# A change to a kernel

A Trainium2 kernel in raw Bass. Each change is traced through the code before it is run; then its result is given, and at the end why.

## The inputs

From the reference program:

~~~python
kernel_name = 'mk_seq_postln_d1_jaxref_r8_9eb48a'
~~~

The reference program's inputs, by name, type and shape:

~~~text
L0_attn_hidden_states: float32 [16, 256, 256]
L0_attn_qkv_w: float32 [6144, 256]
L0_attn_out_w: float32 [256, 2048]
L0_attn_gate_w: float32 [2048, 256]
L0_attn_norm_w: float32 [2048]
L0_ffn_gate_w: float32 [256, 64]
L0_ffn_bias: float32 [64]
L0_ffn_w_gate: float32 [64, 256, 96]
L0_ffn_w_up: float32 [64, 256, 96]
L0_ffn_w_down: float32 [64, 96, 256]
L0_ffn_ws_gate: float32 [256, 96]
L0_ffn_ws_up: float32 [256, 96]
L0_ffn_ws_down: float32 [96, 256]
~~~

## The kernel

This version passes the check below. Parts that the changes do not touch are left out, as marked.

~~~python
import concourse.bass as bass
from concourse import mybir
from contextlib import ExitStack
F32 = mybir.dt.float32
F16 = mybir.dt.float16
U32 = mybir.dt.uint32
ALU = mybir.AluOpType
ACT = mybir.ActivationFunctionType
P = 128
SEQS, T, HID = 16, 256, 256
TOK = SEQS * T
HEADS, HD = 32, 64
INNER = HEADS * HD
QH = 4
NQ = HEADS // QH
STEPS = SEQS * NQ
NT = T // P
NC = HID // P
QW, GW, OW = NC * 3 * 256, NC * 256, 2 * HID
PREP = QW + GW + OW
W_SCALE = 1024.0
EPS = 1e-5
EXP, TOPK, GROUPS, TOPG, FF = 64, 6, 8, 4, 96
CAP = 2 * ((2 * 128) * TOPK // EXP)
ROUTE_SCALE = 2.5
PAIRS = EXP // 2
ROW = HID + EXP
BANDS = 112
BAND = 64
# ... lines 30 to 39 left out
FACT = 4
UNIT_EARLY = 3
# ... lines 42 to 45 left out
PARTS = 4
# ... lines 47 to 51 left out
def parts_split(quad, part):
    before = sum(len(split_ranges(i)) + 1 for i in range(quad))
    return before + part * len(split_ranges(quad)) // PARTS + 1
def wait(eng, sem, value):
    if not (isinstance(value, int) and value <= 0):
        eng.wait_ge(sem, value)
def wait_apart(eng, passed, *waits):
    for sem, v in waits:
# ... lines 60 to 62 left out
    def __init__(self, eng, sem, before, passed=None):
        self.eng, self.sem, self.before, self.n, self.passed = eng, sem, before, 0, passed
# ... lines 65 to 71 left out
def block_kernel(nc, x, xT, wprep, normw, decay, eye, tri, w_router, bias2, w_shared, w_shared_down,
# ... lines 73 to 83 left out
    with ExitStack() as ctx:
        def sb(name, shape, dt=F32):
            return ctx.enter_context(nc.sbuf_tensor(f"sb_{name}", shape, dt))
        def sem(name):
            return ctx.enter_context(nc.semaphore(name))
# ... lines 89 to 92 left out
        D = sb("D", [P, NQ, QH * T])
        nw = sb("nw", [P, HEADS // 2])
        xs = sb("xs", [P, NC * T])
        xh = sb("xh", [P, 2 * NC * T], F16)
        xl = sb("xl", [P, 2 * NC * T], F16)
        xn = sb("xn", [P, NT, HID])
        q32 = sb("q32", [P, 2, T])
        k32 = sb("k32", [P, 2, T])
        qh = [sb(f"qh{i}", [P, 2, T], F16) for i in range(2)]
# ... lines 102 to 110 stand in the diff
        sq = sb("sq", [P, 2 * T])
        fold = sb("fold", [P, T])
        acc = sb("acc", [P, T])
# ... lines 114 to 120 left out
        rstd2 = sb("rstd2", [P, FIN])
        nmr = sb("nmr", [P, FACT, FIN])
# ... lines 123 to 140 stand in the diff
        scb = sb("scb", [P, NT, EXP])
        top = sb("top", [P, NT * GROUPS, 8])
        gs = sb("gs", [P, NT, 2 * GROUPS])
        g8 = sb("g8", [P, NT, 8])
        grep = sb("grep", [P, NT, 2 * GROUPS])
        uns = sb("uns", [P, NT, GROUPS])
        masked = sb("masked", [P, NT, EXP])
        t8 = sb("t8", [P, NT, 8])
        mrep = sb("mrep", [P, NT, EXP])
        mask = sb("mask", [P, NT, EXP], F16)
# ... lines 151 to 166 left out
        slotc = sb("slotc", [EXP, 3 + PAIRS + BAND])
        dummies = sb("dummies", [P, PAIRS])
# ... lines 169 to 175 left out
        flat = stage[:, :, :].rearrange("p s n -> p (s n)")
# ... lines 177 to 185 left out
        D1 = D[:, :, :].rearrange("p q n -> p (q n)")
        Wo32 = Wo[:, :, :, :].rearrange("p w q n -> p (w q n)").bitcast(F32)
        in_w, in_d = 8, NQ * QH * T // PAIR_W
        ring = [W32[:, r * PAIR_W:(r + 1) * PAIR_W] for r in range(in_w)]
        ring += [D1[:, r * PAIR_W:(r + 1) * PAIR_W] for r in range(in_d)]
        ring += [Wo32[:, r * PAIR_W:(r + 1) * PAIR_W] for r in range(RING - in_w - in_d)]
# ... lines 192 to 198 stand in the diff
        ue = [xh[:, :].bitcast(F32), xl[:, :].bitcast(F32), gt[0][:, :], gt[1][:, :]]
        late_sh = [y32[:, :], sq[:, :]] + [a[:, :, :].rearrange("p t n -> p (t n)") for a in (z, xn)]
        late_sh = [a.rearrange("p (k n) -> p k n", k=FIN) for a in late_sh]
        S1 = S[:, :, :].rearrange("p h n -> p (h n)")
# ... lines 203 to 205 left out
        pA, pB, pC, pO = [ctx.enter_context(nc.psum_tensor(n, [P, 512], F32)) for n in ("pA", "pB", "pC", "pO")]
        pS = ctx.enter_context(nc.psum_tensor("pS", [P, QH, 512], F32))
        pT, pH, pHT, pDn = [pA, pS[:, 0, :]], [pB, pS[:, 1, :]], [pC, pC], [pS[:, 2, :], pS[:, 3, :]]
        pGU, pUD = [pA, pS[:, 0, :]], [pS[:, 2, :], pS[:, 3, :]]
# ... lines 210 to 212 left out
        s_tri = sem("s_tri")
        s_nwin, s_nw = sem("s_nwin"), sem("s_nw")
# ... lines 215 to 221 stand in the diff
        s_x = sem("s_x")
        s_xn = sem("s_xn")
        s_q, s_k, s_v, s_g = sem("s_q"), sem("s_k"), sem("s_v"), sem("s_g")
        s_qe, s_ke, s_ve, s_ge = sem("s_qe"), sem("s_ke"), sem("s_ve"), sem("s_ge")
# ... lines 226 to 231 stand in the diff
        s_sq = sem("s_sq")
        s_fold, s_acc = sem("s_fold"), sem("s_acc")
        s_D = sem("s_D")
        s_ss, s_sse = sem("s_ss"), sem("s_sse")
# ... lines 236 to 239 left out
        s_x1 = sem("s_x1")
        s_T, s_x1T = sem("s_T"), sem("s_x1T")
        s_r, s_th = sem("s_r"), sem("s_th")
        s_route = sem("s_route")
        s_mask, s_w = sem("s_mask"), sem("s_w")
        s_wshh, s_wshl = sem("s_wshh"), sem("s_wshl")
        s_x1h, s_x1l = sem("s_x1h"), sem("s_x1l")
        s_x1s = sem("s_x1s")
# ... lines 248 to 252 left out
        s_cum, s_cume = sem("s_cum"), sem("s_cume")
# ... lines 254 to 268 left out
        s_fp = sem("s_fp")
        s_fadd, s_fst, s_fag = sem("s_fadd"), sem("s_fst"), sem("s_fag")
# ... lines 271 to 277 stand in the diff
            return not isinstance(g, int) or 0 <= g < STEPS
        def sequences(eng, step):
            for q in range(NQ):
                step(0, q)
            with eng.Fori(1, SEQS) as b:
                for q in range(NQ):
                    step(b, q)
            for q in range(NQ):
                step(SEQS, q)
        def behind(b):
            return not (isinstance(b, int) and b == 0)
        @block.sync
        def _(sp):
            def load_weights(Q):
                if Q >= 2:
# ... lines 293 to 299 stand in the diff
            sp.dma_start(nw[:, :], normw).then_inc(s_nwin, 16)
            sp.dma_start(stage[:, 0, PARTS * PART:PREP], wprep[0][:, PARTS * PART:PREP]).then_inc(s_stage[0], 16)
            load_weights(1)
# ... lines 303 to 310 stand in the diff
            for Q in range(3, NQ):
                load_weights(Q)
                load_decays(Q)
                if Q == NQ // 2:
                    for dst, src in small:
                        sp.dma_start(dst, src).then_inc(s_const, 16)
            sp.wait_ge(s_init, 1)
            sp.dma_start(sums[UNITS_AHEAD * T:TOK, :].rearrange("(p r) m -> p r m", p=P),
                         zeros[:, :].unsqueeze(1).broadcast_to([P, (TOK - UNITS_AHEAD * T) // P, HID])).then_inc(s_zero, 16)
            for i, done in enumerate((s_rows, s_x1r, s_x1s)):
                at = REGIONS * TOK + i * P
                sp.dma_start(sums[at:at + P, :], zeros[:, :]).then_inc(done, 16)
            def load_tokens(b):
                sp.wait_ge(s_z, b)
                sp.dma_start(xn[:, :, :], x_t[bass.ds(b - 1, 1)].rearrange("o p t n -> (o p) t n")).then_inc(s_xn, 16)
            def store_x1(b):
                sp.wait_ge(s_x1, b)
                sp.dma_start(x1_t[bass.ds(b - 1, 1)].rearrange("o p t n -> (o p) t n"), xr[:, :, 0:HID]).then_inc(s_x1r, 16)
            def store_split(b):
                sp.wait_ge(s_x1l, b)
                sp.dma_start(x1_split[bass.ds(b - 1, 1)].rearrange("o p n -> (o p) n"),
                             x1hl[:, :, :, :].rearrange("p w c n -> p (w c n)")).then_inc(s_x1s, 16)
            def store_rows(b):
                sp.wait_ge(s_w, b)
                sp.dma_start(rows_t[bass.ds(b - 1, 1)].rearrange("o p t n -> (o p) t n"), xr[:, :, :]).then_inc(s_rows, 16)
            with sp.Fori(1, SEQS) as b:
                sp.wait_ge(s_x, b + 1)
# ... lines 338 to 344 left out
            load_tokens(SEQS)
            def load_unit(j):
                sp.dma_start(units[j].rearrange("p w c n -> p (w c n)"), x1_split[j]).then_inc(s_un[j >= UNIT_EARLY], 16)
            def load_pair(p, r):
# ... lines 349 to 354 stand in the diff
            for j in range(UNIT_EARLY, SEQS - 1):
                load_unit(j)
            for r in range(in_w):
                load_pair(r, r)
            sp.wait_ge(s_Sm, 2 * STEPS)
# ... lines 360 to 363 left out
            sp.wait_ge(s_ids, 1)
            sp.dma_start(ids_t.rearrange("k e n -> (k e) n"), idss[:, 0:CAP]).then_inc(s_idr, 16)
            sp.wait_ge(s_idr, 16)
            sp.dma_start(same[BAND:BANDS, :, :], ids_t[:, 0, :].unsqueeze(0).broadcast_to([CAP, PAIRS, CAP])).then_inc(s_idb, 16)
            sp.wait_ge(s_D, STEPS)
            for p in range(FIRST_PAIRS, PAIRS):
                sp.wait_ge(s_md, p - FIRST_PAIRS + 1)
# ... lines 371 to 378 left out
        def _(pe):
            def group(dst, terms, **kw):
                for i, (a, m) in enumerate(terms):
                    last = nc.tensor.matmul(dst, a, m, start=(i == 0), stop=(i == len(terms) - 1), **kw)
                return last
# ... lines 384 to 420 left out
            def scores(q, h):
                pe.wait_ge(s_ql, h + 1)
                pe.wait_ge(s_kl, h + 1)
                wait(pe, s_Sm, 2 * h)
                i = q % 2
                products = [(kh[i], qh[i]), (kl[i], qh[i]), (kh[i], ql[i])]
                for u in range(2):
                    for k0, q0, at in ((0, 0, 0), (P, P, T)):
                        for n, (k, x_) in enumerate(products):
                            for e, (lo, hi) in enumerate(HALF):
                                last = nc.tensor.matmul(pS[:, 2 * u + e, at:at + T - q0], k[lo:hi, u, k0:k0 + P],
# ... lines 432 to 449 stand in the diff
                if q == 0:
                    pe.wait_ge(s_z, b + 1)
                for u in range(2):
                    for t in range(NT):
                        for n, (w, y) in enumerate(PASSES):
                            last = nc.tensor.matmul(
                                pO[:, t * HID:(t + 1) * HID], (yh, yl)[y][:, u * T + t * P:u * T + (t + 1) * P],
# ... lines 457 to 493 stand in the diff
                    pe.wait_ge(s_x1l, SEQS)
                if j < UNITS_AHEAD:
                    wait(pe, s_uact, j - 1)
# ... lines 497 to 505 left out
            def unit_down(j):
                pe.wait_ge(s_ush, j + 1)
                if j < UNITS_AHEAD:
                    wait(pe, s_uev, j - 1)
                for t in range(NT):
                    if j < UNITS_AHEAD:
                        last = group(pUD[j % 2][:, t * HID:(t + 1) * HID], [(us[0:FF, j % 2, t * P:(t + 1) * P], wsd[:, :])])
                    else:
                        last = group(pO[:, t * HID:(t + 1) * HID], [(us[0:FF, j % 2, t:T:FIN], wsd[:, :])])
                last.then_inc(s_udn, 1)
# ... lines 516 to 552 stand in the diff
                    pe.wait_ge(s_tri, 1)
            sequences(pe, step)
            pe.wait_ge(s_ids, 1)
            for dst, a in ((pC, bandg), (pO, bands)):
                last = nc.tensor.matmul(dst[0:BANDS, 0:PAIRS], a[:, :], pairof, start=True, stop=True)
            last.then_inc(s_idp, 1)
            for u in "g11 d10 d11".split():
# ... lines 560 to 563 left out
            def transpose_tokens(p):
                r = p % XRING
                wait(pe, s_xgT, p - 1)
# ... lines 567 to 619 left out
        def _(act):
# ... lines 621 to 640 left out
            def act_q(q, g):
                act.wait_ge(s_q, g + 1)
                wait(act, s_ql, g)
                wait(act, s_S, 2 * (g - 1))
                bank = pA[:, :].rearrange("p (u n) -> p u n", u=2)
                nc.scalar.activation(q32[:, :, :], bank, ACT.Silu, scale=1 / W_SCALE)
                nc.scalar.activation(qh[q % 2][:, :, :], bank, ACT.Silu, scale=1 / W_SCALE).then_inc(s_qe, 1)
            def act_k(q, g):
                act.wait_ge(s_k, g + 1)
                wait(act, s_kl, g)
                bank = pB[:, :].rearrange("p (u n) -> p u n", u=2)
                nc.scalar.activation(k32[:, :, :], bank, ACT.Silu, scale=1 / W_SCALE)
# ... lines 653 to 671 stand in the diff
                bank = pGU[j % 2] if j < UNITS_AHEAD else pO
                nc.scalar.activation(us[0:FF, j % 2, :], bank[0:FF, 0:T], ACT.Silu, scale=1 / W_SCALE)
                nc.scalar.activation(uu[0:FF, j % 2, :], bank[0:FF, T:2 * T], ACT.Copy, scale=1 / W_SCALE).then_inc(s_uact, 1)
            def unit_store(j):
                act.wait_ge(s_udn, j + 1)
                wait(act, s_ust[j % UEV], 16 * (j // UEV))
                nc.scalar.activation(ue[j % UEV], pUD[j % 2][:, :], ACT.Copy).then_inc(s_uev, 1)
                act.wait_ge(s_uev, j + 1)
                act.dma_start(shared_t[j], ue[j % UEV].rearrange("p (t n) -> p t n", t=NT)).then_inc(s_ust[j % UEV], 16)
            def unit_keep(j):
                act.wait_ge(s_udn, j + 1)
                nc.scalar.activation(late_sh[j - UNITS_AHEAD], pO[:, :].rearrange("p (k n) -> p k n", k=FIN),
# ... lines 684 to 703 stand in the diff
                if has(g):
# ... lines 705 to 725 stand in the diff
            nc.scalar.activation(xh[:, 0:NC * T], xs[:, :], ACT.Copy).then_inc(s_xh, 1)
            split_weights(0)
            sequences(act, step)
            for u in TAIL[NQ].split():
                unit(u)
            def evacuate(p):
                act.wait_ge(s_mT, p + 1)
                wait(act, s_mgu, p - 1)
                bank = pT[p % 2][:, :].rearrange("p (c n) -> p c n", c=4)
                nc.scalar.activation(xgT[:, p % 2, :, :], bank[:, 0:NC, 0:BANDS], ACT.Copy).then_inc(s_xgT, 1)
            def inner(p):
                act.wait_ge(s_mgu, p + 1)
                wait(act, s_mh, p - 1)
                nc.scalar.activation(mhs[:, p % 2, :], pH[p % 2][0:BANDS, 0:FF], ACT.Silu).then_inc(s_mhs, 1)
            def evacuate_inner(p):
                act.wait_ge(s_mht, p + 1)
                wait(act, s_md, p - 1)
# ... lines 743 to 755 left out
            for c in range(FINALS):
                act.wait_ge(s_nm, c + 1)
                for k in range(FIN):
                    last = nc.scalar.activation(fin[c][:, 1, k, :], fin[c][:, 0, k, :], ACT.Identity,
                                                scale=frs[:, c % FACT, k:k + 1], bias=nmr[:, c % FACT, k:k + 1])
# ... lines 761 to 764 left out
        def _(dve):
            def split_weights(Q, parts=range(PARTS + 1)):
                i = Q % 2
                for n, (a, z_) in enumerate(split_ranges(Q)):
                    if n not in parts:
                        continue
                    dve.wait_ge(s_wh, parts_split(Q, 0) + n)
                    nc.vector.scalar_tensor_tensor(Wv[:, 1, Q, a:z_], stage[:, i, a:z_], W_SCALE, Wv[:, 0, Q, a:z_],
                                                   ALU.mult, ALU.subtract).then_inc(s_wl, 1)
                if PARTS not in parts:
                    return
                dve.wait_ge(s_wh, parts_split(Q, PARTS))
                for u in range(2):
                    a = QW + GW + u * HID
                    cols = slice(u * HID, (u + 1) * HID)
                    last = nc.vector.scalar_tensor_tensor(Wo[:, 1, Q, cols], stage[:, i, a:a + HID],
                                                          nw[:, 2 * Q + u:2 * Q + u + 1], Wo[:, 0, Q, cols],
                                                          ALU.mult, ALU.subtract)
                last.then_inc(s_wl, 1)
            def gate(q, h):
                dve.wait_ge(s_C, h + 1)
                dve.wait_ge(s_ge, h + 1)
                nc.vector.scalar_tensor_tensor(y32[:, :], gt[q % 2][:, :], 1.0, pC[:, :], ALU.add, ALU.mult).then_inc(s_y, 1)
            def low_y(h):
                dve.wait_ge(s_yh, h + 1)
                nc.vector.tensor_tensor(yl[:, :], y32[:, :], yh[:, :], ALU.subtract).then_inc(s_yl, 1)
            def low_q(q, g):
                dve.wait_ge(s_qe, g + 1)
                nc.vector.tensor_tensor(ql[q % 2][:, :, :], q32[:, :, :], qh[q % 2][:, :, :], ALU.subtract).then_inc(s_ql, 1)
# ... lines 794 to 808 stand in the diff
                nc.vector.tensor_scalar(ssv[:, :], pC[:, 0:NT], f / INNER, f * EPS, ALU.mult, ALU.add).then_inc(s_sse, 1)
            def residual(b):
# ... lines 811 to 826 left out
            def normed(b):
                dve.wait_ge(s_rstd2, b)
                dve.wait_ge(s_rows, 16 * b)
                dve.wait_ge(s_x1r, 16 * b)
                for t in range(NT):
                    last = nc.vector.tensor_scalar(xr[:, t, 0:HID], z[:, t, :], mv[:, t, 0:1], rstd2[:, t:t + 1],
                                                   ALU.subtract, ALU.mult)
                last.then_inc(s_x1, 1)
            route = {}
            def route_scores(b):
                chain = route["chain"] = Chain(dve, s_route, ROUTE_LINKS * (b - 1), s_dve_passed)
                dve.wait_ge(s_th, b)
                chain.link(nc.vector.tensor_scalar(sc[:, :, :], th[:, :, :], 0.5, 0.5, ALU.mult, ALU.add))
                chain.link(nc.vector.tensor_tensor(scb[:, :, :], sc[:, :, :], b2[:, :, :], ALU.add))
                by_group = scb[:, :, :].rearrange("p t (g e) -> p (t g) e", g=GROUPS)
                for k in range(NT * GROUPS):
                    last = nc.vector.max(top[:, k, :], by_group[:, k, :])
                chain.link(last)
                best = top[:, :, :].rearrange("p (t g) e -> p t g e", t=NT)
                chain.link(nc.vector.tensor_tensor(gs[:, :, 0:GROUPS], best[:, :, :, 0], best[:, :, :, 1], ALU.add))
# ... lines 847 to 856 left out
            def route_experts(b):
                chain = route["chain"]
                out3 = [a[:, :, :].rearrange("p t (g e) -> p (t g) e", g=GROUPS) for a in (masked, scb)]
                dropped = uns[:, :, :].rearrange("p t g -> p (t g)").unsqueeze(2).broadcast_to([P, NT * GROUPS, EXP // GROUPS])
                chain.link(nc.vector.scalar_tensor_tensor(out3[0], dropped, NEG, out3[1], ALU.mult, ALU.add))
                for t in range(NT):
                    last = nc.vector.max(t8[:, t, :], masked[:, t, :])
                chain.link(last)
                chain.link(nc.vector.memset(t8[:, :, TOPK:8], NEG))
                for t in range(NT):
                    last = nc.vector.match_replace(mrep[:, t, :], t8[:, t, :], masked[:, t, :], NEG)
                chain.link(last)
                nc.vector.tensor_tensor(mask[:, :, :], mrep[:, :, :], masked[:, :, :], ALU.not_equal).then_inc(s_mask, 1)
            def route_weights(b):
                chain = route["chain"]
                dve.wait_ge(s_mask, b)
                for t in range(NT):
                    last = nc.vector.scalar_tensor_tensor(wsel[:, t, :], mask[:, t, :], 1.0, sc[:, t, :], ALU.mult, ALU.mult,
                                                          accum_out=wsum[:, t:t + 1])
                chain.link(last)
                chain.link(nc.vector.reciprocal(wrec[:, :], wsum[:, :]))
                for t in range(NT):
                    last = nc.vector.tensor_scalar(xr[:, t, HID:ROW], wsel[:, t, :], wrec[:, t:t + 1], ROUTE_SCALE,
                                                   ALU.mult, ALU.mult)
                last.then_inc(s_w, 1)
                assert chain.n == ROUTE_LINKS, chain.n
            def unit_product(j):
                dve.wait_ge(s_uact, j + 1)
                nc.vector.tensor_tensor(us[0:FF, j % 2, :], us[0:FF, j % 2, :], uu[0:FF, j % 2, :], ALU.mult).then_inc(s_ush, 1)
# ... lines 886 to 888 left out
            def running_counts(b):
                dve.wait_ge(s_cum, b)
                nc.vector.tensor_scalar(cumb[:, 0:T], pC[0:EXP, 0:T], carry[:, 0:1], None, ALU.add).then_inc(s_cume, 1)
            def search(b):
                wait_apart(dve, s_dve_passed, (s_cume, b))
                for k in range(0, CAP, 8):
                    nc.vector.max_index(found[:, k:k + 8], vals[:, k:k + 8], cumb[:, :])
            def fill_slots(b):
                chain = Chain(dve, s_find, FIND_LINKS * (b - 1), s_dve_passed)
                chain.link(nc.vector.tensor_copy(carry[:, :], cumb[:, T - 1:T]))
                chain.link(nc.vector.tensor_copy(foundf[:, :], found[:, :]))
                chain.link(nc.vector.tensor_scalar(pen[:, :], foundf[:, :], float(T), FAR, ALU.is_ge, ALU.mult))
                chain.link(nc.vector.scalar_tensor_tensor(cand[:, :], foundf[:, :], first[:, 0:1], pen[:, :], ALU.add, ALU.add))
                nc.vector.tensor_tensor(ids[:, 0:CAP], ids[:, 0:CAP], cand[:, :], ALU.min)
                chain.link(nc.vector.tensor_scalar(first[:, :], first[:, :], float(T), None, ALU.add))
                assert chain.n == FIND_LINKS, chain.n
            def step(b, q):
# ... lines 906 to 930 stand in the diff
                if has(g):
# ... lines 932 to 959 stand in the diff
            nc.vector.memset(z[:, :, :], 0.0).then_inc(s_z, 1)
            for a, value in ((ones[:, :], 1.0), (gs[:, :, :], NEG), (carry[:, :], 0.0), (first[:, :], 0.0),
# ... lines 962 to 964 left out
            nc.vector.tensor_tensor(xl[:, 0:NC * T], xs[:, :], xh[:, 0:NC * T], ALU.subtract).then_inc(s_x, 1)
            split_weights(0, range(PARTS))
            dve.wait_ge(s_nwin, 16)
            nc.vector.tensor_scalar(nw[:, :], nw[:, :], W_SCALE, None, ALU.mult).then_inc(s_nw, 1)
# ... lines 969 to 1012 left out
            for c in range(FINALS + 2):
# ... lines 1014 to 1026 left out
                if c >= 2:
                    i = (c - 2) % FACT
                    dve.wait_ge(s_frs, c - 1)
                    nc.vector.scalar_tensor_tensor(nmr[:, i, :], fmv[:, i, :, 0], -1.0, frs[:, i, :],
                                                   ALU.mult, ALU.mult).then_inc(s_nm, 1)
# ... lines 1032 to 1040 left out
        def _(pool):
            def split_tokens(b):
                at = (b % 2) * (NC * T)
                waits = [(s_xin, 16 * (b + 1))]
                if not (isinstance(b, int) and b < 2):
                    waits.append((s_g, NQ * (b - 1)))
                wait_apart(pool, s_pool_passed, *waits)
# ... lines 1048 to 1053 stand in the diff
                nc.gpsimd.tensor_tensor(fold[:, :], sq[:, 0:T], sq[:, T:2 * T], ALU.add).then_inc(s_fold, 1)
                if q == 0:
                    wait_apart(pool, s_pool_passed, (s_fold, h + 1), (s_ss, b))
                    nc.gpsimd.tensor_copy(acc[:, :], fold[:, :]).then_inc(s_acc, 1)
                else:
                    pool.wait_ge(s_fold, h + 1)
                    nc.gpsimd.tensor_tensor(acc[:, :], acc[:, :], fold[:, :], ALU.add).then_inc(s_acc, 1)
            def unit_product(j):
                pool.wait_ge(s_uact, j + 1)
                nc.gpsimd.tensor_tensor(us[0:FF, j % 2, :], us[0:FF, j % 2, :], uu[0:FF, j % 2, :], ALU.mult).then_inc(s_ush, 1)
# ... lines 1064 to 1084 stand in the diff
                    split_tokens(b + 1)
            nc.gpsimd.memset(mhalf[:, :], -0.5).then_inc(s_mhalf, 1)
            nc.gpsimd.iota(vals[:, :], [[1, CAP]], base=1, channel_multiplier=0, allow_small_or_imprecise_dtypes=True).then_inc(s_mhalf, 1)
            sequences(pool, step)
            def gather(p):
                r = p % XRING
                wait(pool, s_mh, p + 1 - XRING)
                nc.gpsimd.indirect_dma_start(xg[:, r, :], None, grows[:, :],
                                             bass.IndirectOffsetOnAxis(ap=gidx[:, p:p + 1], axis=0)).then_inc(s_gath[r], 16)
            def scatter(p):
                pool.wait_ge(s_wo, p + 1)
                wait(pool, s_sc[p % 2], 16 * (p // 2))
# ... lines 1097 to 1099 left out
            pool.wait_ge(s_rows, 16 * (SEQS + 1))
# ... lines 1101 to 1120 left out
def kernel(**inputs):
# ... lines 1122 to 1132 left out
    decay = np.where(dist >= 0, np.exp(-slope.astype(np.float64)[:, None, None] * np.maximum(dist, 0)), 0.0).astype(np.float32)
    decay = decay.reshape(NQ, QH, P, T).transpose(0, 2, 1, 3).reshape(NQ, P, QH * T)
    tri = np.concatenate([np.triu(np.ones((P, P), np.float32)), np.ones((P, T - P), np.float32)], axis=1)
# ... lines 1136 to 1138 left out
    pair = np.arange(PAIRS)
    slot_consts = np.concatenate([e[:, None] % 2 == np.arange(2)[None, :], e[:, None] // 2 == np.arange(PAIRS)[None, :],
# ... lines 1141 to 1168 left out
~~~

## The check

Each version is built for the chip and then run in the instruction-level simulator with its race detector on. The run must end, and the outputs must be finite and agree with the reference within bounds. A version can fail by a data race, a semaphore race, a deadlock, NaN or inf, wrong values, a read of memory that it has not written, or a refusal by the build. The simulator fills memory that was never written with NaN and refuses most reads of bytes that still belong to an earlier tile.

## Change 1, to the kernel above

~~~diff
--- before.py
+++ after.py
@@ -102,9 +102,13 @@
         ql = [sb(f"ql{i}", [P, 2, T], F16) for i in range(2)]
         kh = [sb(f"kh{i}", [P, 2, T], F16) for i in range(2)]
         kl = [sb(f"kl{i}", [P, 2, T], F16) for i in range(2)]
-        v32 = [sb(f"v32{i}", [P, NT, QH * HD]) for i in range(2)]
+        v32 = sb("v32", [P, NT, QH * HD])
+        vh = [sb(f"vh{i}", [P, NT, QH * HD], F16) for i in range(2)]
+        vl = [sb(f"vl{i}", [P, NT, QH * HD], F16) for i in range(2)]
         gt = [sb(f"gt{i}", [P, 2 * T]) for i in range(2)]
         S = sb("S", [P, QH, T + P])
+        Sh = sb("Sh", [P, QH, T + P], F16)
+        Sl = sb("Sl", [P, QH, T + P], F16)
         y32 = sb("y32", [P, 2 * T])
         yh = sb("yh", [P, 2 * T], F16)
         yl = sb("yl", [P, 2 * T], F16)
@@ -123,18 +127,18 @@
         frs = sb("frs", [P, FACT, FIN])
         fmv = sb("fmv", [P, FACT, FIN, 2])
         xr = sb("xr", [P, NT, ROW])
+        in_xr = xr[:, :, :].rearrange("p t n -> p (t n)")
+        wsh = in_xr[:, 0:NC * 2 * FF].rearrange("p (c n) -> p c n", c=NC)
+        triu32 = in_xr[:, NC * 2 * FF:NC * 2 * FF + T]
         x1T = sb("x1T", [P, NC, T])
         x1hl = sb("x1hl", [P, 2, NC, T], F16)
-        xe = sb("xe", [P, UNIT_EARLY, 2 * NC * T], F16)
         wr = sb("wr", [P, NC, EXP])
-        wsh = sb("wsh", [P, NC, 2 * FF])
         wshh = sb("wshh", [P, NC, 2 * FF], F16)
         wshl = sb("wshl", [P, NC, 2 * FF], F16)
         wsd = sb("wsd", [FF, HID])
         b2 = sb("b2", [P, NT, EXP])
         ident = sb("ident", [P, P])
         triu = sb("triu", [P, T], F16)
-        triu32 = sb("triu32", [P, T])
         ones = sb("ones", [P, 1])
         th = sb("th", [P, NT, EXP])
         sc = sb("sc", [P, NT, EXP])
@@ -192,7 +196,8 @@
         ring_gu = [s[:, 0:4 * NC * FF].rearrange("p (e c n) -> p e c n", e=2, c=NC) for s in ring]
         ring_d = [s[0:FF, 4 * NC * FF:PAIR_W].rearrange("p (e n) -> p e n", e=2) for s in ring]
         late = 2 * in_w * PAIR_W
-        units = [xe[:, j, :] for j in range(UNIT_EARLY)]
+        xe = flat.bitcast(F16)
+        units = [xe[:, j * 2 * NC * T:(j + 1) * 2 * NC * T] for j in range(UNIT_EARLY)]
         units += [W[:, late + j * 2 * NC * T:late + (j + 1) * 2 * NC * T] for j in range(SEQS - 1 - UNIT_EARLY)]
         units = [u.rearrange("p (w c n) -> p w c n", w=2, c=NC) for u in units] + [x1hl[:, :, :, :]]
         us, uu = q32, k32
@@ -215,7 +220,7 @@
         s_mhalf = sem("s_mhalf")
         s_part = [sem(f"s_part{i}") for i in range(PARTS)]
         s_stage = [sem(f"s_stage{i}") for i in range(2)]
-        s_decay = [sem(f"s_decay{i}") for i in range(NQ)]
+        s_decay = [sem(f"s_decay{i}") for i in range(2)]
         s_wh, s_wl = sem("s_wh"), sem("s_wl")
         s_xin = sem("s_xin")
         s_xh = sem("s_xh")
@@ -226,6 +231,8 @@
         s_ql, s_kl = sem("s_ql"), sem("s_kl")
         s_S = sem("s_S")
         s_Sm = sem("s_Sm")
+        s_Sh, s_Sl0, s_Sl1 = sem("s_Sh"), sem("s_Sl0"), sem("s_Sl1")
+        s_vh, s_vl = sem("s_vh"), sem("s_vl")
         s_C = sem("s_C")
         s_y = sem("s_y")
         s_yh, s_yl = sem("s_yh"), sem("s_yl")
@@ -271,7 +278,9 @@
         s_fv, s_frs, s_nm, s_fo, s_out = sem("s_fv"), sem("s_frs"), sem("s_nm"), sem("s_fo"), sem("s_out")
         block = ctx.enter_context(nc.Block())
         HALF = [(0, 64), (64, 128)]
-        TAIL = ["g0 g1", "d0 g2 d1 g3 d2 g4", "", "d3 d4", "g5 g6 d5 g7 d6", "", "g8 d7 g9 d8 g10 d9", "", "g11 d10 d11"]
+        TAIL = ["g0 g1", "d0 g2", "d1 g3 d2 g4", "", "g5 g6 d5 g7 d6", "g8 d7 g9 d8 g10 d9", "", "", "g11 d10 d11"]
+        BETWEEN = "d3 d4"
+        HALVES = [(0, T), (T, T + P)]
         UP_AT = {2 + 6 * i: UNITS_AHEAD + i for i in range(SEQS - UNITS_AHEAD)}
         DOWN_AT = {p + 2: j for p, j in UP_AT.items()}
         def has(g):
@@ -293,7 +302,8 @@
                     sp.wait_ge(s_wl, parts_split(Q - 2, PARTS))
                 sp.dma_start(stage[:, Q % 2, :], wprep[Q]).then_inc(s_stage[Q % 2], 16)
             def load_decays(Q):
-                sp.dma_start(D[:, Q, :], decay[Q]).then_inc(s_decay[Q], 16)
+                wait(sp, s_decay[Q % 2], 16 * (Q // 2))
+                sp.dma_start(D[:, Q, :], decay[Q]).then_inc(s_decay[Q % 2], 16)
             sp.dma_start(xs[:, :].rearrange("p (c n) -> p c n", c=NC), xT_t[0]).then_inc(s_xin, 16)
             for i in range(PARTS):
                 sp.dma_start(stage[:, 0, i * PART:(i + 1) * PART], wprep[0][:, i * PART:(i + 1) * PART]).then_inc(s_part[i], 16)
@@ -303,8 +313,8 @@
             load_decays(0)
             load_weights(2)
             load_decays(1)
-            small = [(ident[:, :], eye), (triu32[:, :], tri), (wr[:, :, :], w_router), (b2[:, :, :], bias2),
-                     (wsh[:, :, :], w_shared), (wsd[:, :], w_shared_down), (slotc[:, :], slot_consts), (dummies[:, :], dummy_rows)]
+            small = [(ident[:, :], eye), (triu32, tri), (wr[:, :, :], w_router), (b2[:, :, :], bias2),
+                     (wsh, w_shared), (wsd[:, :], w_shared_down), (slotc[:, :], slot_consts), (dummies[:, :], dummy_rows)]
             sp.wait_ge(s_x, 1)
             sp.dma_start(xs[:, :].rearrange("p (c n) -> p c n", c=NC), xT_t[1]).then_inc(s_xin, 16)
             load_decays(2)
@@ -349,6 +359,7 @@
                 sp.dma_start(ring[r][:, 0:4 * NC * FF], w_experts[p]).then_inc(s_ring[r], 16)
                 sp.dma_start(ring[r][0:FF, 4 * NC * FF:PAIR_W], w_down[p]).then_inc(s_ring[r], 16)
             sp.wait_ge(s_x1s, 16 * SEQS)
+            sp.wait_ge(s_wl, parts_split(NQ - 1, PARTS))
             for j in range(UNIT_EARLY):
                 load_unit(j)
             sp.wait_ge(s_g, STEPS)
@@ -432,18 +443,21 @@
                                                         x_[lo:hi, u, q0:T], start=(n == 0), stop=(n == len(products) - 1))
                     last.then_inc(s_S, 1)
             def attention(q, h):
-                pe.wait_ge(s_Sm, 2 * h + 2)
-                pe.wait_ge(s_ve, h + 1)
+                pe.wait_ge(s_Sl0, h + 1)
+                pe.wait_ge(s_Sl1, h + 1)
+                pe.wait_ge(s_vl, h + 1)
                 wait(pe, s_sq, h)
+                wait(pe, s_y, h)
                 i = q % 2
+                products = [(vh[i], Sh), (vl[i], Sh), (vh[i], Sl)]
                 for u in range(2):
-                    for t in range(NT):
-                        for e in range(2):
-                            head = 2 * u + e
-                            last = nc.tensor.matmul(pC[64 * e:64 * e + 64, u * T + t * P:(u + 1) * T],
-                                                    v32[i][:, t, head * HD:(head + 1) * HD],
-                                                    S[:, head, 0:T] if t == 0 else S[:, head, T:T + P],
-                                                    start=(t == 0), stop=(t == NT - 1))
+                    for t, (a, z_) in enumerate(HALVES):
+                        for n, (v, s) in enumerate(products):
+                            for e in range(2):
+                                head = 2 * u + e
+                                last = nc.tensor.matmul(pC[64 * e:64 * e + 64, u * T + t * P:(u + 1) * T],
+                                                        v[:, t, head * HD:(head + 1) * HD], s[:, head, a:z_],
+                                                        start=(t == 0 and n == 0), stop=(t == NT - 1 and n == len(products) - 1))
                 last.then_inc(s_C, 1)
             def output(b, q, h):
                 pe.wait_ge(s_yl, h + 1)
@@ -457,37 +471,40 @@
                                 Wo[:, w, q, u * HID:(u + 1) * HID], start=(q == 0 and u == 0 and t == 0 and n == 0),
                                 stop=(q == NQ - 1 and u == 1 and n == 2), skip_group_check=True)
                 last.then_inc(s_D, 1)
-            def piece(b, q, h):
-                if q in (1, 2, 3, 5):
-                    wait(pe, s_sq, h)
-                if q == 1:
-                    pe.wait_ge(s_acc, 8 * b)
-                    for t in range(NT):
-                        last = group(pC[:, t:t + 1], [(acc[:, t * P:(t + 1) * P], ones[:, 0:1])])
-                    last.then_inc(s_ss, 1)
-                if q == 2:
-                    pe.wait_ge(s_x1, b)
-                    for t in range(NT):
-                        for c in range(NC):
-                            last = nc.tensor.transpose(pC[:, c * T + t * P:c * T + (t + 1) * P],
-                                                       xr[:, t, c * P:(c + 1) * P], ident[:, :])
-                    last.then_inc(s_T, 1)
-                if q == 3:
-                    pe.wait_ge(s_x1T, b)
-                    for t in range(NT):
-                        last = group(pC[:, t * EXP:(t + 1) * EXP],
-                                     [(x1T[:, c, t * P:(t + 1) * P], wr[:, c, :]) for c in range(NC)])
-                    last.then_inc(s_r, 1)
-                if q == 5:
-                    pe.wait_ge(s_mask, b)
-                    nc.tensor.matmul(pC[0:EXP, 0:T], mask[:, 0, :], triu[:, 0:T], start=True, stop=False)
-                    nc.tensor.matmul(pC[0:EXP, P:T], mask[:, 1, :], triu[:, 0:P], start=False, stop=True).then_inc(s_cum, 1)
+            def bank_free(attended):
+                wait(pe, s_sq, attended)
+                wait(pe, s_y, attended)
+            def sum_squares(b, attended):
+                bank_free(attended)
+                pe.wait_ge(s_acc, 8 * b)
+                for t in range(NT):
+                    last = group(pC[:, t:t + 1], [(acc[:, t * P:(t + 1) * P], ones[:, 0:1])])
+                last.then_inc(s_ss, 1)
+            def transpose_rows(b, attended):
+                bank_free(attended)
+                pe.wait_ge(s_x1, b)
+                for t in range(NT):
+                    for c in range(NC):
+                        last = nc.tensor.transpose(pC[:, c * T + t * P:c * T + (t + 1) * P],
+                                                   xr[:, t, c * P:(c + 1) * P], ident[:, :])
+                last.then_inc(s_T, 1)
+            def router(b):
+                pe.wait_ge(s_x1T, b)
+                for t in range(NT):
+                    last = group(pC[:, t * EXP:(t + 1) * EXP],
+                                 [(x1T[:, c, t * P:(t + 1) * P], wr[:, c, :]) for c in range(NC)])
+                last.then_inc(s_r, 1)
+            def count(b, attended):
+                bank_free(attended)
+                pe.wait_ge(s_mask, b)
+                nc.tensor.matmul(pC[0:EXP, 0:T], mask[:, 0, :], triu[:, 0:T], start=True, stop=False)
+                nc.tensor.matmul(pC[0:EXP, P:T], mask[:, 1, :], triu[:, 0:P], start=False, stop=True).then_inc(s_cum, 1)
             def unit_gate_up(j):
                 if j == 0:
                     pe.wait_ge(s_wshl, 1)
                     pe.wait_ge(s_ve, STEPS)
                 if j == 1:
-                    pe.wait_ge(s_Sm, 2 * STEPS - 1)
+                    pe.wait_ge(s_Sm, 2 * STEPS)
                 if j < SEQS - 1:
                     pe.wait_ge(s_un[j >= UNIT_EARLY], 16 * (UNIT_EARLY if j < UNIT_EARLY else SEQS - 1 - UNIT_EARLY))
                 else:
@@ -516,37 +533,54 @@
             def unit(u):
                 (unit_gate_up if u[0] == "g" else unit_down)(int(u[1:]))
             def bank_of_attention(b, q):
-                done = {2: s_sse, 3: s_x1T, 4: s_th, 6: s_cume}.get(q)
+                done = {2: s_sse, 4: s_th, 6: s_cume}.get(q)
                 if behind(b) and done is not None:
                     pe.wait_ge(done, b)
             def step(b, q):
                 g = b * NQ + q
                 tail = isinstance(b, int) and b == SEQS
                 if tail and q >= 2:
-                    piece(b, q, STEPS)
-                    for u in {2: "d3 d4", 3: "g5 g6 d5 g7 d6", 5: "g8 d7 g9 d8 g10 d9"}.get(q, "").split():
+                    if q == 2:
+                        output(b, (q - 3) % NQ, g - 3)
+                        sum_squares(b, STEPS)
+                    if q == 4:
+                        transpose_rows(b, STEPS)
+                        for u in BETWEEN.split():
+                            unit(u)
+                        router(b)
+                    if q == 5:
+                        pe.wait_ge(s_th, b)
+                        count(b, STEPS)
+                    for u in TAIL[q].split():
                         unit(u)
                     return
                 if has(g):
                     project_q(b, q, g)
+                if behind(b) and q == 2:
+                    sum_squares(b, g - 2)
+                if has(g):
                     project_k(b, q, g)
+                if behind(b) and q == 4:
+                    router(b)
                 if has(g - 1):
                     scores((q - 1) % NQ, g - 1)
+                if tail and q == 1:
+                    output(b, (q - 3) % NQ, g - 3)
                 if has(g - 2):
                     bank_of_attention(b, q)
                     attention((q - 2) % NQ, g - 2)
-                if tail:
-                    for u in ("g0 g1", "d0 g2")[q].split():
-                        unit(u)
                 if has(g):
                     project_v(b, q, g)
+                if has(g - 3) and not (tail and q == 1):
+                    output(b, (q - 3) % NQ, g - 3)
+                if behind(b) and q == 3:
+                    transpose_rows(b, g - 1)
+                if has(g):
                     project_gate(b, q, g)
-                if has(g - 2):
-                    output(b, (q - 2) % NQ, g - 2)
-                if behind(b):
-                    piece(b, q, g - 1)
-                if tail and q == 1:
-                    for u in "d1 g3 d2 g4".split():
+                if behind(b) and q == 5:
+                    count(b, g - 1)
+                if tail:
+                    for u in TAIL[q].split():
                         unit(u)
                 if isinstance(b, int) and b == 0 and q == NQ - 1:
                     pe.wait_ge(s_const, 16 * 8)
@@ -653,19 +687,30 @@
                 nc.scalar.activation(kh[q % 2][:, :, :], bank, ACT.Silu, scale=1 / W_SCALE).then_inc(s_ke, 1)
             def act_v(q, g):
                 act.wait_ge(s_v, g + 1)
+                wait(act, s_vl, g)
+                nc.scalar.activation(v32[:, :, :].rearrange("p t n -> p (t n)"), pA[:, :], ACT.Silu,
+                                     scale=1 / W_SCALE).then_inc(s_ve, 1)
+            def high_v(q, g):
+                act.wait_ge(s_ve, g + 1)
                 wait(act, s_C, g - 1)
-                nc.scalar.activation(v32[q % 2][:, :, :].rearrange("p t n -> p (t n)"), pA[:, :], ACT.Silu,
-                                     scale=1 / W_SCALE).then_inc(s_ve, 1)
+                nc.scalar.activation(vh[q % 2][:, :, :], v32[:, :, :], ACT.Copy).then_inc(s_vh, 1)
+            def high_S(h, i):
+                act.wait_ge(s_Sm, 2 * h + i + 1)
+                wait(act, s_C, h)
+                a, z_ = HALVES[i]
+                nc.scalar.activation(Sh[:, :, a:z_], S[:, :, a:z_], ACT.Copy).then_inc(s_Sh, 1)
             def act_gate(q, g):
                 act.wait_ge(s_g, g + 1)
                 wait(act, s_y, g - 1)
                 nc.scalar.activation(gt[q % 2][:, :], pB[:, :], ACT.Tanh, scale=0.5 / W_SCALE).then_inc(s_ge, 1)
-            def act_y(h):
+            def squares(h):
+                act.wait_ge(s_C, h + 1)
+                wait(act, s_fold, h)
+                nc.scalar.activation(sq[:, :], pC[:, :], ACT.Square).then_inc(s_sq, 1)
+            def high_y(h):
                 act.wait_ge(s_y, h + 1)
                 wait(act, s_D, h)
                 nc.scalar.activation(yh[:, :], y32[:, :], ACT.Copy).then_inc(s_yh, 1)
-                wait(act, s_fold, h)
-                nc.scalar.activation(sq[:, :], pC[:, :], ACT.Square).then_inc(s_sq, 1)
             def unit_inner(j):
                 act.wait_ge(s_ugu, j + 1)
                 wait(act, s_udn, j - 1)
@@ -684,20 +729,18 @@
                                      ACT.Copy).then_inc(s_uev, 1)
             def unit(u):
                 (unit_inner if u[0] == "g" else unit_store)(int(u[1:]))
-            def piece(b, q):
-                if q == 3:
-                    act.wait_ge(s_T, b)
-                    act.wait_ge(s_x1s, 16 * b)
-                    nc.scalar.activation(x1T[:, :, :].rearrange("p c n -> p (c n)"), pC[:, :], ACT.Copy)
-                    nc.scalar.activation(x1hl[:, 0, :, :].rearrange("p c n -> p (c n)"), pC[:, :], ACT.Copy).then_inc(s_x1T, 1)
-                if q == 4:
-                    act.wait_ge(s_r, b)
-                    nc.scalar.activation(th[:, :, :].rearrange("p t n -> p (t n)"), pC[:, 0:NT * EXP], ACT.Tanh,
-                                         scale=0.5).then_inc(s_th, 1)
+            def evacuate_x1(b):
+                act.wait_ge(s_T, b)
+                act.wait_ge(s_x1s, 16 * b)
+                nc.scalar.activation(x1T[:, :, :].rearrange("p c n -> p (c n)"), pC[:, :], ACT.Copy)
+                nc.scalar.activation(x1hl[:, 0, :, :].rearrange("p c n -> p (c n)"), pC[:, :], ACT.Copy).then_inc(s_x1T, 1)
+            def evacuate_router(b):
+                act.wait_ge(s_r, b)
+                nc.scalar.activation(th[:, :, :].rearrange("p t n -> p (t n)"), pC[:, 0:NT * EXP], ACT.Tanh,
+                                     scale=0.5).then_inc(s_th, 1)
             def step(b, q):
                 g = b * NQ + q
-                if behind(b):
-                    piece(b, q)
+                tail = isinstance(b, int) and b == SEQS
                 early = isinstance(b, int) and b == 0 and q + 1 < EARLY
                 if isinstance(b, int) and b == 0 and EARLY <= q + 1 < NQ:
                     split_weights(q + 1)
@@ -705,21 +748,38 @@
                     act_q(q, g)
                 if early:
                     split_weights(q + 1, (0, 1))
+                if behind(b) and q == 4 and not tail:
+                    evacuate_router(b)
                 if has(g):
                     act_k(q, g)
                 if early:
                     split_weights(q + 1, (2,))
+                if has(g - 1):
+                    high_S(g - 1, 0)
                 if has(g - 2):
-                    act_y(g - 2)
+                    squares(g - 2)
+                    high_y(g - 2)
                 if has(g):
                     act_v(q, g)
+                if has(g - 1):
+                    high_S(g - 1, 1)
+                if has(g):
                     if early:
                         split_weights(q + 1, (3, PARTS))
                     act_gate(q, g)
+                if behind(b) and q == 3 and not tail:
+                    evacuate_x1(b)
+                if has(g):
+                    high_v(q, g)
                 if isinstance(b, int) and b == 0 and q == NQ - 1:
                     act.wait_ge(s_const, 16 * 8)
-                    nc.scalar.activation(wshh[:, :, :], wsh[:, :, :], ACT.Copy, scale=W_SCALE).then_inc(s_wshh, 1)
-                if isinstance(b, int) and b == SEQS:
+                    nc.scalar.activation(wshh[:, :, :], wsh, ACT.Copy, scale=W_SCALE).then_inc(s_wshh, 1)
+                if tail and q == 4:
+                    evacuate_x1(b)
+                    for u in BETWEEN.split():
+                        unit(u)
+                    evacuate_router(b)
+                if tail:
                     for u in TAIL[q].split():
                         unit(u)
             act.wait_ge(s_xin, 16)
@@ -794,15 +854,19 @@
             def low_k(q, g):
                 dve.wait_ge(s_ke, g + 1)
                 nc.vector.tensor_tensor(kl[q % 2][:, :, :], k32[:, :, :], kh[q % 2][:, :, :], ALU.subtract).then_inc(s_kl, 1)
-            def decayed(b, q, h, u):
-                dve.wait_ge(s_S, 2 * h + u + 1)
-                if isinstance(b, int) and u == 0 and b == 0:
-                    dve.wait_ge(s_decay[q], 16)
-                d = D[:, q, :].rearrange("p (h n) -> p h n", h=QH)[:, 2 * u:2 * u + 2, :]
-                pair = pS[:, 2 * u:2 * u + 2, :]
-                nc.vector.tensor_tensor(S[:, 2 * u:2 * u + 2, 0:T], pair[:, :, 0:T], d, ALU.mult)
-                nc.vector.tensor_tensor(S[:, 2 * u:2 * u + 2, T:T + P], pair[:, :, T:T + P],
-                                        d[:, :, 0:P], ALU.mult).then_inc(s_Sm, 1)
+            def decayed(b, q, h):
+                dve.wait_ge(s_S, 2 * h + 2)
+                if isinstance(b, int) and b == 0:
+                    dve.wait_ge(s_decay[q % 2], 16 * (q // 2 + 1))
+                d = D[:, q, :].rearrange("p (h n) -> p h n", h=QH)
+                wait(dve, s_Sl0, h)
+                nc.vector.tensor_tensor(S[:, :, 0:T], pS[:, :, 0:T], d, ALU.mult).then_inc(s_Sm, 1)
+                wait(dve, s_Sl1, h)
+                nc.vector.tensor_tensor(S[:, :, T:T + P], pS[:, :, T:T + P], d[:, :, 0:P], ALU.mult).then_inc(s_Sm, 1)
+            def low_S(h):
+                dve.wait_ge(s_Sh, 2 * h + 2)
+                a, z_ = HALVES[1]
+                nc.vector.tensor_tensor(Sl[:, :, a:z_], S[:, :, a:z_], Sh[:, :, a:z_], ALU.subtract).then_inc(s_Sl1, 1)
             def norm_sums(b):
                 f = (2 * W_SCALE) ** 2
                 dve.wait_ge(s_ss, b)
@@ -906,25 +970,20 @@
                 g = b * NQ + q
                 if isinstance(b, int) and b == 0 and q == NQ - 1:
                     dve.wait_ge(s_const, 16 * 8)
-                    nc.vector.tensor_copy(triu[:, :], triu32[:, :]).then_inc(s_tri, 1)
+                    nc.vector.tensor_copy(triu[:, :], triu32).then_inc(s_tri, 1)
                     dve.wait_ge(s_mhalf, 2)
                     nc.vector.tensor_copy(cumb[:, T:T + CAP], vals[:, :])
                 if behind(b):
                     if q == 2:
                         norm_sums(b)
+                    if q == 3:
                         residual(b)
                     if q == 4:
                         low_x1(b)
-                        route_scores(b)
                     if q == 5:
                         route_groups(b)
-                        route_experts(b)
                     if q == 6:
                         running_counts(b)
-                        search(b)
-                    if q == 7:
-                        fill_slots(b)
-                        route_weights(b)
                 early = isinstance(b, int) and b == 0 and q + 1 < EARLY
                 if isinstance(b, int) and b == 0 and EARLY <= q + 1 < NQ:
                     split_weights(q + 1)
@@ -932,28 +991,38 @@
                     low_q(q, g)
                 if early:
                     split_weights(q + 1, (0, 1))
+                if has(g - 1):
+                    decayed(b, (q - 1) % NQ, g - 1)
+                if behind(b) and q == 3:
+                    normed(b)
                 if has(g):
                     low_k(q, g)
                 if early:
                     split_weights(q + 1, (2,))
-                if behind(b) and q == 2:
-                    normed(b)
                 if has(g - 2):
                     gate((q - 2) % NQ, g - 2)
+                if behind(b) and q == 5:
+                    route_experts(b)
                 if has(g - 1):
-                    decayed(b, (q - 1) % NQ, g - 1, 0)
+                    low_S(g - 1)
                 if has(g - 2):
                     low_y(g - 2)
-                if has(g - 1):
-                    decayed(b, (q - 1) % NQ, g - 1, 1)
                 if early:
                     split_weights(q + 1, (3, PARTS))
+                if behind(b):
+                    if q == 4:
+                        route_scores(b)
+                    if q == 6:
+                        search(b)
+                    if q == 7:
+                        fill_slots(b)
+                        route_weights(b)
                 if isinstance(b, int) and b == 0 and q == NQ - 1:
-                    dve.wait_ge(s_decay[q], 16)
+                    dve.wait_ge(s_decay[q % 2], 16 * (q // 2 + 1))
                     dve.wait_ge(s_wshh, 1)
-                    nc.vector.scalar_tensor_tensor(wshl[:, :, :], wsh[:, :, :], W_SCALE, wshh[:, :, :], ALU.mult,
+                    nc.vector.scalar_tensor_tensor(wshl[:, :, :], wsh, W_SCALE, wshh[:, :, :], ALU.mult,
                                                    ALU.subtract).then_inc(s_wshl, 1)
-                if isinstance(b, int) and b == SEQS and q == 2:
+                if isinstance(b, int) and b == SEQS and q == 3:
                     for a in (wo, mh):
                         nc.vector.memset(a, 0.0)
             nc.vector.memset(zeros[:, :], 0.0).then_inc(s_init, 1)
@@ -1048,6 +1117,14 @@
                 nc.gpsimd.tensor_copy(xh[:, bass.ds(at, NC * T)], xs[:, :]).then_inc(s_xh, 1)
                 pool.wait_ge(s_xh, b + 1)
                 nc.gpsimd.tensor_tensor(xl[:, bass.ds(at, NC * T)], xs[:, :], xh[:, bass.ds(at, NC * T)], ALU.subtract).then_inc(s_x, 1)
+            def low_v(q, g):
+                pool.wait_ge(s_vh, g + 1)
+                wait(pool, s_C, g - 1)
+                nc.gpsimd.tensor_tensor(vl[q % 2][:, :, :], v32[:, :, :], vh[q % 2][:, :, :], ALU.subtract).then_inc(s_vl, 1)
+            def low_S(h):
+                pool.wait_ge(s_Sh, 2 * h + 1)
+                a, z_ = HALVES[0]
+                nc.gpsimd.tensor_tensor(Sl[:, :, a:z_], S[:, :, a:z_], Sh[:, :, a:z_], ALU.subtract).then_inc(s_Sl0, 1)
             def add_squares(b, q, h):
                 pool.wait_ge(s_sq, h + 1)
                 wait(pool, s_acc, h)
@@ -1064,21 +1141,26 @@
             def step(b, q):
                 g = b * NQ + q
                 last_b = isinstance(b, int) and b == SEQS
-                if last_b and q == 2:
-                    unit_product(2)
+                if has(g - 1):
+                    low_v((q - 1) % NQ, g - 1)
                 if behind(b) and q == 2:
                     pool.wait_ge(s_sse, b)
                     nc.gpsimd.tensor_tensor(rstd1[:, :], ssv[:, :], mhalf[:, 0:NT], ALU.pow).then_inc(s_rstd1, 1)
                     if last_b:
                         unit_product(3)
+                if behind(b) and q == 3:
                     pool.wait_ge(s_var, b)
                     nc.gpsimd.tensor_tensor(rstd2[:, 0:NT], vv[:, 0:NT], mhalf[:, 0:NT], ALU.pow).then_inc(s_rstd2, 1)
+                if has(g - 1):
+                    low_S(g - 1)
                 if has(g - 2):
                     add_squares(b, (q - 2) % NQ, g - 2)
                 if last_b and q == 0:
                     unit_product(0)
                     unit_product(1)
-                if last_b and q == 2:
+                if last_b and q == 1:
+                    unit_product(2)
+                if last_b and q == 3:
                     for j in range(4, UNITS_AHEAD):
                         unit_product(j)
                 if q == 3 and not last_b:
~~~

### Trace

1. The diff in order.
 - Buffers: one `v32`; new fp16 `vh`, `vl`, `Sh`, `Sl`.
 - `wsh` and `triu32` become views of `xr`; `xe` becomes a view of `stage`.
 - `s_decay` shrinks from 8 to 2; `s_Sh`, `s_Sl0`, `s_Sl1`, `s_vh`, `s_vl` are new.
 - `TAIL`, `BETWEEN` and `HALVES` are redrawn.
 - SP: `load_decays` waits; early unit loads wait `s_wl`.
 - PE: three-product attention into pC; pC jobs split into functions; `output` one step later.
 - ACT: `high_v`, `high_S`; `act_y` split into `squares` and `high_y`.
 - DVE: `decayed` merged, `low_S` added, residual and routing moved.
 - Pool: `low_v`, `low_S`, moved unit products.

2. Space and views. Added bytes: vh and vl 4096, Sh and Sl 6144. Removed: one v32 2048, xe 6144, wsh 1536, triu32 1024. Net is -512. The `xr` row is 2*320 = 640 floats; wsh takes 384 and triu32 takes 256, exactly 640. Three early units are 3072 fp16 of 10240 in `stage`.

3. Is `xr` overwritten before its constants are read? DVE reads triu32 and wsh at step (0,7), after `s_const` 128 and `s_wshh` 1. Its first printed `xr` write is `normed(1)`, behind its wait on `s_rstd2`, which Pool raises after its wait on `s_var`, and ACT's read is covered by `s_wshh`. No overlap there.

4. Is `stage` free for `xe`? SP waits `s_wl >= parts_split(7, PARTS)`, the last split increment. DVE waits on `s_wh` before each split, so both readers are done. The memset of `wo` and `mh` moves to tail q=3, after residual. Their addresses are left out. Residual's body is left out too, so no claim is made about it.

5. Decays: can the shared semaphore be met by the wrong DMA? Q=2 waits `s_decay[0] >= 16` before it is issued, Q=4 waits 32, and so on. Only one load per parity is in flight. `decayed` for q=6 waits 64 on parity 0. Step (0,7) waits 64 on parity 1 before the loop. Each threshold has one source.

6. S path, h=0, 1, 127. `decayed(h)` waits `s_S >= 2h+2`, then `s_Sl0 >= h` and `s_Sl1 >= h`. `high_S(h,0)` waits `s_Sm >= 2h+1` and `s_C >= h`; `high_S(h,1)` waits 2h+2. Pool's half waits `s_Sh >= 2h+1`, DVE's half 2h+2. ACT alone raises `s_Sh`, in order. Attention waits both low semaphores at h+1. For h=1, each half of S is rewritten only after that half of h=0 was subtracted, and Sh only after attention 0. The final `s_Sm` is 256, as g1 and SP expect.

7. V path. `act_v(g)` waits `s_vl >= g`, so `low_v(g-1)` has read v32; `high_v(g-1)` precedes it. vh and vl of parity g are rewritten after `s_C >= g-1`, meaning attention g-2 has finished. Pool's operands are all in SBUF, which is legal.

8. Attention accumulation. For u=0, the first product of each e starts over 256 columns; t=1 writes columns 128:256 from S columns 256:384. The two e halves lie in different quadrants. The start for u=1 comes after u=0 is finished, so the per-bank clearing of written bits harms no open sum. Both operands are fp16.

9. Is there a cycle in the new order? At step g, ACT's `high_y(g-2)` waits `s_D >= g-2`. That is `output(g-3)`, which PE issues after `project_v(g)`. It needs `low_y(g-3)` from DVE's previous step. At q=3, output waits `s_z >= b+1`, which should come from residual at DVE's step start; residual needs the output issued at q=2. Transposes wait `s_x1`; DVE reaches `normed` after `decayed(g-1)`, whose scores are already issued. The gate projection follows the transposes, and ACT evacuates after its gate. At q=4, the router comes after project_k and ACT reads it before act_k. At q=5, `s_mask` needs gate g-2, already possible. No printed cycle.

10. Tail. PE runs g0 g1; d0 g2; d1 g3 d2 g4; d3 d4 around the router; then g5 onward. Pool makes 0 and 1 at q=0, 2 at q=1, 3 at q=2. At q=3 it computes rstd2 before units 4 onward. ACT uses the same lists. Unit d2 writes gt0, and `bank_free(128)` before it requires `s_y >= 128`. These line up.

11. Who now reads pC after attention h? Before, `act_y` did `act.wait_ge(s_y, h + 1)` ahead of the Square, so ACT read pC only after DVE's gate. Now `squares(h)` has `act.wait_ge(s_C, h + 1)` and `wait(act, s_fold, h)`. `gate` has waits on `s_C >= h+1` and `s_ge >= h+1`. Does another chain order them?
 For h=0 at step 2, ACT has passed act_k(2) and high_S(1,0), which need decayed(1) only. DVE has passed low_k(2), which needs act_k(2) only. `s_ge >= 1` came at step 0. `s_fold` for h=0 is skipped, and for h=64 it refers to h=63. Neither instruction waits on the other.
 `s_y` is waited for in `high_y`, after the Square. Both are whole-bank 512-column reads released by one increment of `s_C`.

12. Does it matter that both are reads? The Trainium skill's PSUM page says ScalarE and VectorE reading the same bank and quadrant at once is a `PSUM_COLLISION`, reads against reads included, with wrong data for the readers. It asks for a semaphore guard per bank and quadrant. `bank_free` waits for both `s_sq` and `s_y`, which protects pC from PE's next write only; it does not separate the readers. Nothing printed closes this for any h from 0 to 127.

13. Other pC uses. `sum_squares` at q=2 waits g-2 on both counters, matching attention up to g-3, and attention then waits `s_sse`. Transpose and count wait g-1. The router waits `s_x1T`, and `s_th` protects it. Each has one printed reader engine.

14. Weighing. Buffers, counts and progress all hold. The one fault found is the unordered ACT and DVE access to pC, present at every step. The forecast is a race reported as a PSUM bank conflict between `squares` and `gate`. The remaining doubt is whether the detector counts two reads; if it does not, the version should pass.

Verdict before the run: it fails with a data race (chance of passing: 47 in 100).

### Result

The version failed with a data race.

~~~text
PsumBankConflict: PSUM bank conflict (core 0): Activation READ(pC) and the earlier DVE READ(pC) both use PSUM bank 2, partitions 0-31, and nothing orders them: the earlier instruction is DVE instruction #43 and engine Activation is only synchronized with DVE instructions through #40.
Prior Instruction I-4526 : DVE TensorScalarPtr wait:S[s_ge]>=1 out=[dt.float32@sb_y32_set:[[512, 128], [1, 512]]] in=[dt.float32@sb_gt0_set:[[512, 128], [1, 512]], 1, dt.float32@pC_set:[[512, 128], [1, 512]]] op0=AluOpType.add reverse0=False op1=AluOpType.mult reverse1=False apply_transpose=False is_tensor_scalar_addr=False is_scalar_tensor_tensor=True is_tensor_tensor_scan=False negate_second_output=False  update:S[s_y]++1
Current Instruction I-3423 : ACT Activation wait:S[s_C]>=1 out=[dt.float32@sb_sq_set:[[512, 128], [1, 512]]] in=[dt.float32@pC_set:[[512, 128], [1, 512]], 0, 1, 0] func=ActivationFunctionType.Square  update:S[s_sq]++1
~~~

## Trying a fix

Steps 11 and 12 found it. The earlier instruction, DVE #43 (wait `s_ge`>=1, update `s_y`), is `gate` for h=0; the current ACT Square (wait `s_C`>=1) is `squares(0)`. ACT is synchronized with DVE only through #40. `squares` must wait on `s_y`, which `high_y` awaits next anyway.

~~~diff
--- before.py
+++ after.py
@@ -705,5 +705,5 @@
                 nc.scalar.activation(gt[q % 2][:, :], pB[:, :], ACT.Tanh, scale=0.5 / W_SCALE).then_inc(s_ge, 1)
             def squares(h):
-                act.wait_ge(s_C, h + 1)
+                act.wait_ge(s_y, h + 1)
                 wait(act, s_fold, h)
                 nc.scalar.activation(sq[:, :], pC[:, :], ACT.Square).then_inc(s_sq, 1)
~~~

`gate(h)` waits for `s_C` at h+1 and raises `s_y` on completion, so the Square follows both the attention products and the DVE read of pC. The `act_k` and `act_gate` results that `gate(h)` needs are issued before `squares(h)`, and `high_y(h)` already imposed the wait, so no cycle appears. Buffer sizes and counts stay. The remaining risk is a fault hidden in the tail or the reused views. Chance of passing: 73 in 100.

The patched version failed with a data race.

~~~text
RaceCondition: Single-core race (core 0)
WRITE(sb_y32) without proper synchronization with prior op READ(sb_y32) which is DVE instruction #45, but this WRITE is only synchronized with DVE instructions through #44.
Prior Instruction I-4530 : DVE TensorTensor wait:S[s_yh]>=1 out=[dt.float16@sb_yl_set:[[512, 128], [1, 512]]] in=[dt.float32@sb_y32_set:[[512, 128], [1, 512]], dt.float16@sb_yh_set:[[512, 128], [1, 512]]] op=AluOpType.subtract  update:S[s_yl]++1
Current Instruction I-4550 : DVE TensorScalarPtr wait:S[s_ge]>=2 out=[dt.float32@sb_y32_set:[[512, 128], [1, 512]]] in=[dt.float32@sb_gt1_set:[[512, 128], [1, 512]], 1, dt.float32@pC_set:[[512, 128], [1, 512]]] op0=AluOpType.add reverse0=False op1=AluOpType.mult reverse1=False apply_transpose=False is_tensor_scalar_addr=False is_scalar_tensor_tensor=True is_tensor_tensor_scan=False negate_second_output=False  update:S[s_y]++1
~~~

### A second try, on top of the first

The first fault is gone; another shows that it hid. The prior DVE #45 (`s_yh`>=1) is `low_y(0)`, reading y32; the current DVE instruction (`s_ge`>=2) is `gate(1)`, overwriting y32, synchronized with its own engine only through #44. DVE's queue order is not accepted as completion. Before change 1, PE issued `output(0)`, which waits for `s_yl`>=1, before `attention(1)`, so `s_C`>=2 carried the end of `low_y(0)`. The change issues `output(h-1)` after `attention(h)`, and that chain is lost for every h>=1. The gate must wait for `s_yl`>=h. `low_y` had waited for `s_yh`, so this covers ACT's read of y32 too. The other delayed links hold: `high_y` waits for `s_D`, `decayed` for both low-S counts and `act_v` for `s_vl`.

~~~diff
--- before.py
+++ after.py
@@ -845,4 +845,5 @@
                 dve.wait_ge(s_C, h + 1)
                 dve.wait_ge(s_ge, h + 1)
+                wait(dve, s_yl, h)
                 nc.vector.scalar_tensor_tensor(y32[:, :], gt[q % 2][:, :], 1.0, pC[:, :], ALU.add, ALU.mult).then_inc(s_y, 1)
             def low_y(h):
~~~

`gate(h)` now starts after `low_y(h-1)` has finished, for h=1 to 127; h=0 skips the wait. `low_y(h-1)` stands earlier in the DVE queue and needs only `high_y(h-1)` and its `output(h-2)`, both issued without `gate(h)`, so no cycle forms. No buffer or count changes. The run stopped early, at h=1, so a similar lost chain in the norm, routing or tail code may remain. Chance of passing: 70 in 100.

The patched version passed the check.

The pass confirms that the two waits together suffice; the patched version was not run on a chip. The first wait orders the two reads of pC, and so gives up the overlap of the Square with the gate's read. The second wait orders the write of y32 after the read by `low_y(h-1)`, which already stood earlier in the DVE queue. The second cause's "lost for every h>=1" is false at h=127: tail q=1 issues `output(126)` before `attention(127)`. The second forecast's "needs only" omits `gate(h-1)`, for whose `s_y` `high_y(h-1)` waits.

## Why change 1 failed

The Trainium skill's PSUM page decides the first fault: two engines may not access one bank and quadrant at once, reads against reads included. Before the change, `act_y` waited for `s_y` at h+1 ahead of its Square. By that page, reads that overlap in time raise `PSUM_COLLISION` on a chip and mostly return wrong data. This kernel's overlap on a chip is not run.

The second fault rests on another rule: the check does not take the order of DVE's queue as completion. On DVE, a write over bytes that an earlier instruction of the same engine reads needs a semaphore path from that read or an explicit drain. The Trainium skill's VectorE page likewise says that the drain does not make a same-engine read after a write safe; here the order is a write after a read, and it is the run that shows the check's demand. Whether a chip would meet this second fault is not shown. The old place of `output` in PE's order had supplied that path.

The trace in hindsight. The forecast was right, and by the real cause of the first message. The runs settle the doubt in step 14: the detector does count two reads.

Step 14's "Buffers, counts and progress all hold" is false for buffers. Steps 6 and 7 follow the reuse of S and v, but no step follows y32 after `output` moves one step later.

Step 10's "d3 d4 around the router" is false: PE issues both before `router(b)`.

Step 11's "which need decayed(1) only" is false: `act_k(2)` also waits for `s_k >= 3` and `s_kl >= 2`, and `high_S(1,0)` also waits for `s_C >= 1`. None of these covers the gate of h=0.

Steps 3, 4 and 13 stop at left-out lines, such as the bodies of `residual` and `low_x1`.

To carry over. When a change moves or splits an access to a PSUM bank which another engine accesses too, check that a wait still orders the two accesses, in one direction or the other, if they share a quadrant. A shared wait on the matmul's semaphore does not order two readers of one bank and quadrant. When a change issues a job later on any engine, list the buffers whose reuse was ordered through that job's waits.
